# A change to a kernel

A Trainium2 kernel in raw Bass. Each change is traced through the code before it is run; then its result is given, and at the end why.

## The inputs

From the reference program:

~~~python
kernel_name = 'mk_lm_tower_d1_tok_ids768_r4_78b94b'
~~~

The reference program's inputs, by name, type and shape:

~~~text
x: int32 [16, 128]
mask_BS_i1_0: int32 [16, 128]
L0_tok_word_emb: float32 [50257, 192]
L0_tok_pos_emb: float32 [512, 192]
L0_tok_type_emb: float32 [2, 192]
L0_tok_ln_gamma: float32 [192]
L0_tok_ln_beta: float32 [192]
L0_attn_w_qkv: float32 [576, 192]
L0_attn_w_proj: float32 [192, 192]
L0_attn_b_proj: float32 [192]
L0_ffn_Wsc: float32 [192, 4]
L0_ffn_bsc: float32 [4]
L0_ffn_W1c: float32 [4, 192, 768]
L0_ffn_b1c: float32 [4, 768]
L0_ffn_W2c: float32 [4, 768, 192]
L0_ffn_b2c: float32 [4, 192]
L0_ffn_Wsu: float32 [192, 4]
L0_ffn_bsu: float32 [4]
L0_ffn_W1u: float32 [4, 192, 768]
L0_ffn_b1u: float32 [4, 768]
L0_ffn_W2u: float32 [4, 768, 192]
L0_ffn_b2u: float32 [4, 192]
~~~

## The kernel

This version passes the check below. Parts that the changes do not touch are left out, as marked.

~~~python
from contextlib import ExitStack
import concourse.bass as bass
from concourse import mybir
F32 = mybir.dt.float32
F16 = mybir.dt.float16
BF16 = mybir.dt.bfloat16
I32 = mybir.dt.int32
ALU = mybir.AluOpType
ACT = mybir.ActivationFunctionType
AX = mybir.AxisListType.X
ds = bass.ds
P = 128
SEQS = 16
NT = SEQS
N = NT * P
D = 192
# ... lines 17 to 25 left out
E = 4
CAP = N // E
TC = NT + E - 1
TU = (N - CAP) // P + E - 1
TT = TC + TU
EPS = 1e-5
XS = 2.0 ** 11
QS = 2.0 ** 4
VS = 2.0 ** -3
GS = 2.0 ** 6
UN = 1.0 / (XS * XS)
SCORE = HD ** -0.5 / (QS * QS)
TIE = 2.0 ** -28
LOWER = 1.0 - 2.0 ** -24
WE = 2 * F + FC * D
def upto(engine, semaphore, count):
    if not isinstance(count, int) or count > 0:
        engine.wait_ge(semaphore, count)
# ... lines 44 to 48 left out
def clip(count, most):
    return min(count, most) if isinstance(count, int) else count
def within(i, n):
    return not isinstance(i, int) or 0 <= i < n
def build(nc, ids, types, word, pos, type_emb, gamma, beta, wqkvp, b_proj,
          wr, br, wexp, b1, b2, xrows, prow_dram, out):
    with ExitStack() as ctx:
        def sb(name, shape, dt):
            return ctx.enter_context(nc.sbuf_tensor(name, shape, dt))
        def sem(name):
            return ctx.enter_context(nc.semaphore(name))
        ident = sb("ident", [P, P], F32)
        before = sb("before", [P, P], F16)
        ones = sb("ones", [P, P], F16)
        low_rows = sb("low_rows", [P, 1], F32)
# ... lines 64 to 70 stand in the diff
        ids_sb = sb("ids_sb", [P, NT + 1], I32)
        types_sb = sb("types_sb", [P, NT + 1], I32)
        types_f = sb("types_f", [P, NT + 1], F32)
        pos_sb = sb("pos_sb", [P, D], F32)
        ty = sb("ty", [P, 2, D], F32)
        gamma_sb = sb("gamma_sb", [P, D], F32)
        beta_sb = sb("beta_sb", [P, D], F32)
        bproj_sb = sb("bproj_sb", [P, D], F32)
        wr_sb = sb("wr_sb", [P, 2, 2 * E], F32)
        br_sb = sb("br_sb", [P, 2 * E], F32)
        b1_sb = sb("b1_sb", [P, 2 * E, FC], F32)
        b2_sb = sb("b2_sb", [P, 2 * E, D], F32)
        AC = 2 * QC + D + D
        w_hi = sb("w_hi", [P, AC], F16)
        w_lo = sb("w_lo", [P, AC], F16)
        w_mix = sb("w_mix", [P, AC], F16)
        w_tmp = sb("w_tmp", [P, AC], F16)
        stage = sb("stage", [P, 2, WE], F32)
        e_hi = sb("e_hi", [P, 2 * E, WE], F16)
        e_lo = sb("e_lo", [P, 2 * E, WE], F16)
# ... lines 91 to 102 left out
        t_hi = sb("t_hi", [P, 2 * DX], F16)
        t_lo = sb("t_lo", [P, 2 * DX], F16)
        q_low = sb("q_low", [P, QC], F16)
        q_sb = sb("q_sb", [P, 2, QC], F16)
        k_hi = sb("k_hi", [P, 2, QC], F16)
        k_lo = sb("k_lo", [P, 2, QC], F16)
# ... lines 109 to 127 left out
        pmax = sb("pmax", [P, R2], F32)
        eq = sb("eq", [P, R2, E], F32)
        seen = sb("seen", [P, 2, R2], F32)
        oh = sb("oh", [P, R2, E], F16)
        pm_rec = sb("pm_rec", [P, R2], F32)
        scale = sb("scale", [P, R2], F32)
        pm_c = sb("pm_c", [P, NT], F32)
        pmt = sb("pmt", [NT, P], F32)
        prow = sb("prow", [P, N], F32)
        crow = sb("crow", [P, N], F32)
        pml = sb("pml", [NT, P], F32)
        less = sb("less", [P, 2, N], F16)
# ... lines 140 to 142 left out
        ohx = sb("ohx", [P, NT + 1, E], F16)
        tot = sb("tot", [P, E], F32)
        tiles_i = sb("tiles_i", [P, E], I32)
        ends = sb("ends", [P, 3, 2 * E], F32)
        ge = sb("ge", [P, TC, E - 1], F32)
        tile_e = sb("tile_e", [P, TC], F32)
        pos2 = sb("pos2", [P, NT, E], F32)
        pos3 = sb("pos3", [P, NT, E], F32)
        slot = sb("slot", [P, NT], F32)
        slot_i = sb("slot_i", [P, NT], I32)
        slot_hi = sb("slot_hi", [P, NT], I32)
        slot_lo = sb("slot_lo", [P, NT], I32)
        slot_hf = sb("slot_hf", [P, NT], F32)
        slot_lf = sb("slot_lf", [P, NT], F32)
        valid = sb("valid", [P, NT], F32)
        tokv = sb("tokv", [P, NT], F32)
        scv = sb("scv", [P, NT], F32)
        st = stage[:, :, :].rearrange("p a n -> p (a n)")
        oh_s = st[:, 0:N // 2].bitcast(F16).rearrange("p (t s) -> p t s", t=NT)
        at0 = N // 2 + 3 * F
        oh_t = st[:, at0:at0 + NT * TC].rearrange("p (i t) -> p i t", i=NT)
        oh_m = st[:, at0 + NT * TC:at0 + 2 * NT * TC].bitcast(F16).rearrange("p (i a t) -> p i a t", i=NT, a=2)
        inv = sb("inv", [P, 2, TC], F32)
        empty = sb("empty", [P, TC], F32)
        out_f = sb("out_f", [P, TC], F32)
        experts = sb("experts", [1, TT], I32)
        idx_in = sb("idx_in", [P, TT], I32)
        idx_out = sb("idx_out", [P, TT], I32)
        slot_scale = sb("slot_scale", [P, TT], F32)
        now_in = sb("now_in", [P, 2, 1], I32)
        now_out = sb("now_out", [P, 2, 1], I32)
        act = st[:, N // 2:N // 2 + 2 * F].rearrange("p (a f) -> p a f", a=2)
        act_hi = st[:, N // 2 + 2 * F:N // 2 + 3 * F].bitcast(F16).rearrange("p (a f) -> p a f", a=2)
        act_lo = hs[:, 0:F].bitcast(F16).rearrange("p (a f) -> p a f", a=2)
        xg = hs[:, F:F + 2 * DX].rearrange("p (a d) -> p a d", a=2)
        xg_hi = hs[:, F + 2 * DX:F + 3 * DX].bitcast(F16).rearrange("p (a d) -> p a d", a=2)
        xg_lo = hs[:, F + 3 * DX:F + 4 * DX].bitcast(F16).rearrange("p (a d) -> p a d", a=2)
        yb = hs[:, F + 4 * DX:F + 4 * DX + D]
# ... lines 181 to 187 stand in the diff
        s_pm_st, s_pm_ld = [sem("s_pm_st0"), sem("s_pm_st1")], sem("s_pm_ld")
        s_gather, s_scatter = sem("s_gather"), sem("s_scatter")
        s_const, s_pconst, s_types, s_pt = sem("s_const"), sem("s_pconst"), sem("s_types"), sem("s_pt")
        s_dconst = sem("s_dconst")
        s_whi, s_wsplit, s_ehi, s_esplit = sem("s_whi"), sem("s_wsplit"), sem("s_ehi"), sem("s_esplit")
        s_warm = sem("s_warm")
        s_past_dve, s_past_pool, s_past_sp = sem("s_past_dve"), sem("s_past_pool"), sem("s_past_sp")
        s_tsel, s_e0 = sem("s_tsel"), sem("s_e0")
        s_st = [sem(f"s_st{n}") for n in range(3)]
        s_mv = [sem(f"s_mv{n}") for n in range(3)]
        s_ve = [sem(f"s_ve{n}") for n in range(3)]
# ... lines 199 to 202 left out
        s_Q, s_K, s_VY = sem("s_Q"), sem("s_K"), sem("s_VY")
        s_qlow, s_q, s_khi, s_klo = sem("s_qlow"), sem("s_q"), sem("s_khi"), sem("s_klo")
        s_v, s_h2 = sem("s_v"), sem("s_h2")
        s_S = [sem(f"s_S{r}") for r in range(RG)]
        s_max, s_nmax = sem("s_max"), sem("s_nmax")
        s_P = [sem(f"s_P{r}") for r in range(RG)]
        s_PT = [sem(f"s_PT{r}") for r in range(RG)]
        s_PTe = [sem(f"s_PTe{r}") for r in range(RG)]
        s_O, s_rd, s_att = sem("s_O"), sem("s_rd"), sem("s_att")
        s_xn2 = sem("s_xn2")
        s_X2, s_x2t, s_lg = sem("s_X2"), sem("s_x2t"), sem("s_lg")
# ... lines 214 to 220 stand in the diff
        s_XT, s_xhi, s_xlo = sem("s_XT"), sem("s_xhi"), sem("s_xlo")
        s_H = [sem("s_H0"), sem("s_H1")]
        s_g = [sem("s_g0"), sem("s_g1")]
        s_ghi, s_glo = sem("s_ghi"), sem("s_glo")
        s_Y, s_yb, s_y = sem("s_Y"), sem("s_yb"), sem("s_y")
        N_CONST = 8
        wide = lambda t: t.rearrange("p t d -> p (t d)")
        all_hi, all_lo = wide(e_hi[:, :, :]), wide(e_lo[:, :, :])
        def steps(engine, body):
            for i in range(-2, 5):
                body(i, i % 2)
            with engine.Fori(5, NT - 4, 2) as i:
                body(i, 1)
                body(i + 1, 0)
            for i in range(NT - 3, NT + 4):
                body(i, i % 2)
        def has_piece(i):
            return within(i, 4 * E)
        def piece_at(i, par, tensor):
# ... lines 240 to 246 stand in the diff
                    experts[0:1, ds(first, n)], engines=[looked_up], min_val=0, max_val=2 * E - 1,
                    skip_runtime_bounds_check_because="a count of E - 1 comparisons, plus 0 or E")[1]
            def one(t, **kw):
                e = (None, None)
                if looked_up and 0 <= t <= TT:
                    if t in (0, TC):
                        engine.wait_ge(s_route, 1 + (t == TC))
                    first = max(t - 1, 0)
                    found = lookup(first, min(t, TT - 1) - first + 1)
                    e = (found[0] if t > 0 else None, found[-1] if t < TT else None)
                body(t, t % 2, e, **kw)
            def two(t, **kw):
                e = lookup(t - 1, 3) if looked_up else (None, None, None)
                body(t, 0, e[0:2], **kw)
                body(t + 1, 1, e[1:3], **kw)
            for t in range(-2, 4):
                one(t, ranks=True)
            with engine.Fori(4, NT - 1, 2) as t:
                two(t, ranks=True)
            if NT - 1 in after:
                after[NT - 1]()
            for t in range(NT, TC + 1):
                one(t)
                if t in after:
                    after[t]()
            with engine.Fori(TC + 1, TT - 3, 2) as t:
                two(t)
            for t in range(TT - 2, TT + 2):
                one(t)
        block = ctx.enter_context(nc.Block())
        @block.sync
        def _(sp):
            sp.dma_start(ids_sb[:, 0:NT], ids).then_inc(s_ids, 16)
            sp.dma_start(types_sb[:, 0:NT], types).then_inc(s_emb, 16)
            sp.dma_start(wide(ty[:, :, :]), type_emb.broadcast_to([P, 2 * D])).then_inc(s_emb, 16)
            sp.dma_start(pos_sb[:, :], pos).then_inc(s_emb, 16)
            sp.dma_start(st[:, 0:AC], wqkvp[0]).then_inc(s_wqkv, 16)
            sp.dma_start(st[:, AC:2 * AC], wqkvp[1]).then_inc(s_wqkv, 16)
            sp.dma_start(gamma_sb[:, :], gamma.broadcast_to([P, D])).then_inc(s_small, 16)
            sp.dma_start(beta_sb[:, :], beta.broadcast_to([P, D])).then_inc(s_small, 16)
            sp.dma_start(bproj_sb[:, :], b_proj.broadcast_to([P, D])).then_inc(s_small, 16)
            sp.wait_ge(s_word, 16)
            sp.dma_start(wr_sb[:, :, :], wr).then_inc(s_biases, 16)
            sp.dma_start(br_sb[:, :], br.broadcast_to([P, 2 * E])).then_inc(s_biases, 16)
            sp.dma_start(b1_sb[:, :, :], b1).then_inc(s_biases, 16)
# ... lines 292 to 299 stand in the diff
                    alone(sp, s_past_sp)
                    load_piece(i + 1, 1 - par)
                if within(i - 2, NT):
                    b = i - 2
                    sp.wait_ge(s_h2, b + 1)
                    alone(sp, s_past_sp)
                    upto(sp, s_out0, 16 * b)
                    alone(sp, s_past_sp)
                    sp.dma_start(out[ds(b * P, P), :], h2[:, par, :]).then_inc(s_out0, 16)
                    sp.wait_ge(s_xn2, 2 * b + 2)
                    alone(sp, s_past_sp)
                    upto(sp, s_x, 16 * b)
# ... lines 312 to 317 stand in the diff
            for row, (source, ready, to) in enumerate(((pmt, s_pmt, prow), (pml, s_pml, crow))):
                sp.wait_ge(s_pm_st[row], 16)
                sp.dma_start(to[:, :], prow_dram[row:row + 1].broadcast_to([P, N])).then_inc(s_pm_ld, 16)
            sp.wait_ge(s_pm_ld, 32)
        @block.gpsimd
        def _(pool):
            pool.wait_ge(s_ids, 16)
            pool.memset(ids_sb[:, NT:], 0).then_inc(s_pconst, 1)
            pool.memset(types_sb[:, NT:], 0).then_inc(s_pconst, 1)
            pool.memset(minus_half[:, :], -0.5).then_inc(s_const, 1)
# ... lines 328 to 334 left out
            pool.affine_select(out=before[:, :], in_=ones[:, :], compare_op=ALU.is_gt, fill=0.0,
# ... lines 336 to 340 left out
            pool.wait_ge(s_emb, 16 * 3)
            pool.tensor_tensor(pos_sb[:, :], pos_sb[:, :], ty[:, 0, :], ALU.add).then_inc(s_pt, 1)
# ... lines 343 to 347 left out
            def embed(j, par):
                pool.tensor_tensor(we[:, par, :], ty[:, 1, :], types_f[:, ds(j, 1)].broadcast_to([P, D]),
                                   ALU.mult).then_inc(s_tsel, 1)
                pool.tensor_copy(now_in[:, par, :], ids_sb[:, ds(j, 1)]).then_inc(s_now_in, 1)
                pool.wait_ge(s_tsel, j + 1)
                pool.tensor_tensor(we[:, par, :], we[:, par, :], pos_sb[:, :], ALU.add).then_inc(s_e0, 1)
# ... lines 354 to 357 left out
                pool.indirect_dma_start(
                    out=we[:, par, :], out_offset=None, in_=word,
                    in_offset=bass.IndirectOffsetOnAxis(ap=now_in[:, par, :], axis=0),
                    compute_op=ALU.add).then_inc(s_word, 16)
            def rstd_of(n, count):
                pool.wait_ge(s_mv[n], count)
                alone(pool, s_past_pool)
                pool.tensor_scalar(vare[:, n, :], mv[:, n, 1:2], EPS, None, ALU.add).then_inc(s_ve[n], 1)
                if n > 0:
                    pool.tensor_scalar(mneg[:, n, :], mv[:, n, 0:1], -1.0, None, ALU.mult).then_inc(s_mneg[n], 1)
                pool.wait_ge(s_ve[n], count)
                pool.tensor_tensor(rstd[:, n, :], vare[:, n, :], minus_half[:, :], ALU.pow).then_inc(s_rs[n], 1)
            def centred(to, source, n, count, done):
                pool.wait_ge(s_rs[n], count)
                alone(pool, s_past_pool)
                pool.wait_ge(s_mneg[n], count)
                alone(pool, s_past_pool)
                for lo, at in ((0, 0), (P, D)):
                    pool.tensor_scalar(to[:, at:at + D - lo], source[:, lo:], mneg[:, n, :], rstd[:, n, :],
                                       ALU.add, ALU.mult).then_inc(done, 1)
            embed(0, 0)
            pool.wait_ge(s_word, 16)
            embed(1, 1)
            pool.wait_ge(s_small, 16 * 3)
            def body(i, par):
                j = i + 2
                if within(j, NT):
                    rstd_of(0, j + 1)
                    if within(j + 2, NT + 1):
                        pool.wait_ge(s_hg, j + 1)
                        alone(pool, s_past_pool)
                        pool.wait_ge(s_word, 16 * (j + 2))
# ... lines 390 to 395 left out
                    pool.tensor_tensor(wide(hb[:, ds(j % 4, 1), :]), h[:, par, :], bproj_sb[:, :],
                                       ALU.add).then_inc(s_hb, 1)
# ... lines 398 to 405 left out
            pool.iota(iota_s[:, :], pattern=[[1, P]], base=0, channel_multiplier=0,
                      allow_small_or_imprecise_dtypes=True).then_inc(s_const, 1)
            pool.iota(iota_t[:, :], pattern=[[1, TC]], base=0, channel_multiplier=0,
                      allow_small_or_imprecise_dtypes=True).then_inc(s_const, 1)
            pool.iota(token1[:, :], pattern=[[P, NT]], base=1, channel_multiplier=1,
                      allow_small_or_imprecise_dtypes=True).then_inc(s_const, 1)
            pool.affine_select(out=tie[:, :], in_=tie[:, :], compare_op=ALU.is_ge, fill=TIE,
                               base=0, pattern=[[-1, P]], channel_multiplier=1).then_inc(s_dconst, 1)
            pool.wait_ge(s_x, 16 * NT)
            pool.wait_ge(s_word, 16 * (NT + 1))
            pool.wait_ge(s_out0, 16 * NT)
            def tiles(t, par, e, ranks=False):
                g = t + 2
                if within(g, TT):
                    if isinstance(g, int) and g in (0, TC):
                        pool.wait_ge(s_route, 1 + (g == TC))
                    upto(pool, s_gather, 16 * g)
                    pool.tensor_copy(now_in[:, par, :], idx_in[:, ds(g, 1)]).then_inc(s_now_in, 1)
                    pool.wait_ge(s_now_in, NT + 1 + g + 1)
                    upto(pool, s_XT, g - 1)
                    alone(pool, s_past_pool)
                    pool.indirect_dma_start(
                        out=xg[:, par, :], out_offset=None, in_=xrows,
# ... lines 429 to 434 stand in the diff
                    pool.wait_ge(s_y, o + 1)
                    alone(pool, s_past_pool)
                    pool.indirect_dma_start(
                        out=out, out_offset=bass.IndirectOffsetOnAxis(ap=now_out[:, opar, :], axis=0),
                        in_=y[:, opar, :], in_offset=None, bounds_check=N - 1, oob_is_err=False,
                        compute_op=ALU.add).then_inc(s_scatter, 16)
            slot_steps(pool, tiles, {})
            pool.wait_ge(s_scatter, 16 * TT)
        @block.scalar
        def _(act_e):
            act_e.wait_ge(s_wqkv, 32)
            act_e.wait_ge(s_const, 5)
            act_e.activation(w_hi[:, :], st[:, 0:AC], ACT.Copy, scale=XS).then_inc(s_whi, 1)
            act_e.activation(w_tmp[:, :], st[:, AC:2 * AC], ACT.Copy, scale=low_rows[:, :]).then_inc(s_whi, 1)
# ... lines 449 to 451 left out
            def body(i, par):
                def exps(r):
                    if within(i, NT):
                        act_e.wait_ge(s_nmax, 2 * i + r // 2 + 1)
                        upto(act_e, s_PT[r], i)
                        for c in range(CH):
                            ins = act_e.activation(probs[:, r, c, :], bank[:, r, c * P:(c + 1) * P], ACT.Exp,
                                                   bias=negmax[:, r, c:c + 1], scale=SCORE)
# ... lines 460 to 471 left out
                if has_piece(i):
                    act_e.wait_ge(s_exp[par], 8 * (i - par) + 16)
                    to, (a, b) = piece_at(i, par, all_hi), piece_cols[par]
                    if par == 0:
                        act_e.activation(piece_at(i, par, all_hi)[:, 0:F], stage[:, 1, 0:F], ACT.Copy, scale=XS)
                        act_e.activation(piece_at(i, par, all_hi)[:, F:2 * F], stage[:, 1, F:2 * F], ACT.Copy,
                                         scale=low_rows[:, :]).then_inc(s_ehi, 1)
                    else:
                        act_e.activation(to, stage[:, 1, a:b], ACT.Copy, scale=XS).then_inc(s_ehi, 1)
                exps(0)
                exps(1)
                if within(i + 1, NT):
                    act_e.wait_ge(s_K, i + 2)
                    act_e.activation(k_hi[:, 1 - par, :], bank[:, T_BANK, 0:QC], ACT.Copy,
                                     scale=UN * QS).then_inc(s_khi, 1)
                exps(2)
                if within(i + 1, NT):
                    act_e.wait_ge(s_Q, i + 2)
                    upto(act_e, s_q, i + 1)
                    act_e.activation(q_low[:, :], bank[:, Q_BANK, 0:QC], ACT.Copy,
                                     scale=low_heads[:, :]).then_inc(s_qlow, 1)
# ... lines 493 to 496 left out
                if within(i + 2, NT + 3):
# ... lines 498 to 500 left out
                    act_e.activation(t_hi[:, lo:hi], bank[:, T_BANK, lo:hi], ACT.Copy, scale=XS).then_inc(s_Thi, 1)
                evac_pt(3)
            steps(act_e, body)
            act_e.wait_ge(s_r, 3)
            act_e.activation(ex[:, :, :], lg[:, :, :], ACT.Exp).then_inc(s_ex, 1)
            act_e.wait_ge(s_pmT, 1)
            act_e.activation(pmt[:, :], bank[0:NT, 2, 0:P], ACT.Copy).then_inc(s_pmt, 1)
            act_e.activation(q_low[0:1, 0:1], ident[0:1, 0:1], ACT.Gelu).then_inc(s_warm, 1)
            act_e.wait_ge(s_warm, 2)
            def tiles(t, par, e, ranks=False):
                def next_rows():
                    if within(t + 1, TT):
                        act_e.wait_ge(s_XT, t + 2)
                        upto(act_e, s_H[1], t)
                        act_e.activation(xg_hi[:, 1 - par, :], bank[:, 4, 0:DX], ACT.Copy, scale=XS).then_inc(s_xhi, 1)
# ... lines 516 to 521 stand in the diff
                    if within(t, TT):
                        upto(act_e, s_glo, t - 1)
                        for half in range(2):
                            act_e.wait_ge(s_H[half], t + 1)
                            for f in range(half * 3, half * 3 + 3):
                                ins = act_e.activation(
                                    act[:, par, f * P:(f + 1) * P],
                                    bank[:, 2 * par + half, (f % 3) * P:(f % 3 + 1) * P],
                                    ACT.Gelu, bias=b1_sb[:, ds(e[1], 1), f:f + 1].rearrange("p a b -> p (a b)"),
                                    scale=UN)
                            ins.then_inc(s_g[half], 1)
                        act_e.wait_ge(s_g[1], t + 1)
                        upto(act_e, s_Y, t - 1)
                        act_e.activation(act_hi[:, par, :], act[:, par, :], ACT.Copy, scale=GS).then_inc(s_ghi, 1)
                stages(next_rows, this_tile, late(t))
            slot_steps(act_e, tiles, {}, mybir.EngineType.Activation)
        @block.vector
        def _(dve):
            stt = dve.scalar_tensor_tensor
            dve.wait_ge(s_const, 5)
            dve.tensor_scalar(low_heads_i[:, :], low_heads_i[:, :], HD, None, ALU.bitwise_and).then_inc(s_r, 1)
            dve.wait_ge(s_r, 1)
            dve.memset(v_sb[:, :, :, HD:HD + 1], 1.0).then_inc(s_v, 1)
            dve.wait_ge(s_v, 1)
            dve.tensor_scalar(low_heads[:, :], low_heads_i[:, :], UN * QS / HD, None, ALU.mult).then_inc(s_dconst, 1)
            dve.wait_ge(s_whi, 1)
            stt(out=w_lo[:, :], in0=st[:, 0:AC], scalar=XS, in1=w_hi[:, :], op0=ALU.mult,
                op1=ALU.subtract).then_inc(s_wsplit, 1)
            dve.wait_ge(s_whi, 2)
            stt(out=w_mix[:, :], in0=st[:, AC:2 * AC], scalar=XS, in1=w_tmp[:, :], op0=ALU.mult,
                op1=ALU.subtract).then_inc(s_wsplit, 1)
            def bn_stats(n, source, ready, count):
                dve.wait_ge(ready, count)
                alone(dve, s_past_dve)
                dve.bn_stats(out=stats[:, n, :], in_=source).then_inc(s_st[n], 1)
            def bn_aggr(n, count, used, used_count):
                upto(dve, used, used_count)
                alone(dve, s_past_dve)
                dve.wait_ge(s_st[n], count)
                alone(dve, s_past_dve)
                dve.bn_aggr(out=mv[:, n, :], in_=stats[:, n, :]).then_inc(s_mv[n], 1)
            def body(i, par):
                j, k = i + 2, i + 1
                def maxima(r):
                    if within(i, NT):
                        dve.wait_ge(s_S[r], i + 1)
                        dve.tensor_reduce(rawmax[:, r, :], bank[:, r, 0:QC].rearrange("p (c k) -> p c k", c=CH),
                                          AX, ALU.max, negate=True).then_inc(s_max, 1)
                def scaled(r0, r1):
                    if within(i, NT):
                        dve.wait_ge(s_max, RG * i + r1)
                        upto(dve, s_P[r1 - 1], i)
                        dve.tensor_scalar(negmax[:, r0:r1, :], rawmax[:, r0:r1, :], SCORE, None,
                                          ALU.mult).then_inc(s_nmax, 1)
                if within(j, NT):
                    dve.wait_ge(s_mv[0], j + 1)
                    upto(dve, s_h, j)
                    stt(out=hg[:, :], in0=we[:, par, :], scalar=mv[:, 0, 0:1], in1=gamma_sb[:, :],
                        op0=ALU.subtract, op1=ALU.mult).then_inc(s_hg, 1)
                if within(i - 1, NT):
                    dve.wait_ge(s_O, i)
                    o = bank[:, Q_BANK, 0:HEADS * (HD + 1)].rearrange("p (h e) -> p h e", h=HEADS)
                    dve.reciprocal(rden[:, :, :], o[:, :, HD:HD + 1]).then_inc(s_rd, 1)
                if within(i - 1, NT):
                    dve.wait_ge(s_rd, i)
                    dve.wait_ge(s_T, i + 2)
                    for h0, at in ((0, 0), (P // HD, D)):
                        n = HEADS - h0
                        dve.tensor_tensor(att[:, at:at + n * HD].rearrange("p (h e) -> p h e", h=n),
                                          o[:, h0:HEADS, 0:HD], rden[:, h0:HEADS, :].broadcast_to([P, n, HD]),
                                          ALU.mult).then_inc(s_att, 1)
# ... lines 593 to 597 left out
                if within(j, NT):
# ... lines 599 to 602 left out
                    stt(out=h[:, par, :], in0=hg[:, :], scalar=rstd[:, 0, :], in1=beta_sb[:, :],
                        op0=ALU.mult, op1=ALU.add).then_inc(s_h, 1)
# ... lines 605 to 607 left out
                if within(k, NT):
                    upto(dve, s_S[RG - 1], k - 1)
                    dve.wait_ge(s_khi, k + 1)
                    stt(out=k_lo[:, 1 - par, :], in0=bank[:, T_BANK, 0:QC], scalar=UN * QS,
                        in1=k_hi[:, 1 - par, :], op0=ALU.mult, op1=ALU.subtract).then_inc(s_klo, 1)
                if within(j, NT):
                    bn_aggr(1, j + 1, s_xn, 2 * j)
                if within(k, NT):
                    dve.wait_ge(s_qlow, k + 1)
                    stt(out=q_sb[:, 1 - par, :], in0=bank[:, Q_BANK, 0:QC], scalar=UN * QS, in1=q_low[:, :],
                        op0=ALU.mult, op1=ALU.subtract).then_inc(s_q, 1)
                if within(k, NT + 5):
                    dve.wait_ge(s_VY, i + 2)
                if within(k, NT):
                    upto(dve, s_O, i)
                    dve.tensor_scalar(v_sb[:, 1 - par, :, 0:HD],
                                      bank[:, V_BANK, 0:D].rearrange("p (h e) -> p h e", h=HEADS),
                                      UN * VS, None, ALU.mult).then_inc(s_v, 1)
                if within(i - 2, NT):
# ... lines 627 to 629 left out
                    stt(out=h2[:, par, :], in0=bank[:, V_BANK, D:2 * D], scalar=UN / VS,
                        in1=wide(hb[:, ds((i - 2) % 4, 1), :]), op0=ALU.mult, op1=ALU.add).then_inc(s_h2, 1)
                if within(i - 4, NT):
                    dve.tensor_copy(wide(logits[:, ds(i - 4, 1), :]),
# ... lines 634 to 636 left out
                if has_piece(i):
                    dve.wait_ge(s_ehi, i + 1)
                    a, b = piece_cols[par]
                    stt(out=piece_at(i, par, all_lo), in0=stage[:, 1, a:b], scalar=XS,
                        in1=piece_at(i, par, all_hi), op0=ALU.mult, op1=ALU.subtract).then_inc(s_esplit, 1)
                if within(i - 2, NT):
                    bn_aggr(2, i - 1, s_xn2, 2 * (i - 2))
                if within(j + 1, NT):
                    bn_stats(0, we[:, 1 - par, :], s_word, 16 * (j + 2))
                if within(j, NT + 3):
                    dve.wait_ge(s_Thi, i + 3)
                    lo, hi = (0 if within(j, NT) else DX), (2 * DX if within(i - 1, NT) else DX)
                    stt(out=t_lo[:, lo:hi], in0=bank[:, T_BANK, lo:hi], scalar=XS, in1=t_hi[:, lo:hi],
                        op0=ALU.mult, op1=ALU.subtract).then_inc(s_Tlo, 1)
                if within(j + 1, NT):
                    bn_aggr(0, j + 2, s_rs[0], j + 1)
            dve.wait_ge(s_small, 16 * 3)
            bn_stats(0, we[:, 0, :], s_word, 16)
# ... lines 655 to 666 stand in the diff
                                  br_sb[:, :].unsqueeze(1).broadcast_to([P, NT, 2 * E]), ALU.add))
            dve.tensor_reduce(top[:, :], by_router, AX, ALU.max).then_inc(s_rd, 1)
            dve.wait_ge(s_rd, NT + 1)
            own(dve.tensor_tensor(lg[:, :, :], by_router, spread(top[:, :], R2), ALU.subtract))
            dve.wait_ge(s_ex, 1)
            own(dve.tensor_reduce(den[:, :], ex[:, :, :], AX, ALU.add))
            own(dve.reciprocal(rec[:, :], den[:, :]))
            own(dve.tensor_tensor(pr[:, :, :], ex[:, :, :], spread(rec[:, :], R2), ALU.mult))
            own(dve.tensor_reduce(pmax[:, :], pr[:, :, :], AX, ALU.max))
# ... lines 676 to 694 stand in the diff
            def route_in(u):
                if u == 0:
                    dve.tensor_copy(ohx[:, 0:NT, :], oh_r[:, :, 0, :]).then_inc(s_ohx, 1)
                    return
                dve.wait_ge(s_cnt, NT)
                own(dve.tensor_tensor(rank4[:, :, :], bank[:, 6, 0:NT * E].rearrange("p (i e) -> p i e", e=E),
                                      oh_r[:, :, 0, :], ALU.mult))
                own(dve.tensor_reduce(rank[:, :], rank4[:, :, :], AX, ALU.add))
                own(dve.tensor_scalar(dropped[:, :], rank[:, :], float(CAP), None, ALU.is_ge))
                dve.tensor_tensor(ohx[:, 0:NT, :], oh_r[:, :, 1, :], spread(dropped[:, :], NT),
# ... lines 705 to 710 stand in the diff
                own(dve.tensor_scalar(tiles_i[:, :], tiles_i[:, :], 7, None, ALU.logical_shift_right))
# ... lines 712 to 761 stand in the diff
                def next_rows():
                    if within(t + 1, TT):
                        dve.wait_ge(s_xhi, t + 2)
                        stt(out=xg_lo[:, 1 - par, :], in0=bank[:, 4, 0:DX], scalar=XS, in1=xg_hi[:, 1 - par, :],
                            op0=ALU.mult, op1=ALU.subtract).then_inc(s_xlo, 1)
                def this_tile():
                    if ranks and within(t, NT):
                        if isinstance(t, int) and t == 0:
                            dve.wait_ge(s_pm_ld, 32)
                            dve.wait_ge(s_dconst, 2)
                        block = ds(t * P, P)
# ... lines 773 to 779 left out
                        stt(out=less[:, par, block], in0=prow[:, block], scalar=pm_c[:, ds(t, 1)],
                            in1=tie[:, :], op0=ALU.subtract, op1=ALU.is_lt).then_inc(s_less, 1)
                    if within(t - 1, TT):
                        o = t - 1
                        dve.wait_ge(s_Y, o + 1)
                        upto(dve, s_y, o)
                        stt(out=yb[:, :], in0=bank[:, 5, 0:D], scalar=1.0 / (XS * GS),
                            in1=wide(b2_sb[:, ds(e[0], 1), :]), op0=ALU.mult, op1=ALU.add).then_inc(s_yb, 1)
                    if within(t, TT):
                        dve.wait_ge(s_ghi, t + 1)
                        upto(dve, s_Y, t - 1)
                        stt(out=act_lo[:, par, :], in0=act[:, par, :], scalar=GS, in1=act_hi[:, par, :],
                            op0=ALU.mult, op1=ALU.subtract).then_inc(s_glo, 1)
                stages(next_rows, this_tile, late(t))
# ... lines 794 to 803 stand in the diff
            pe.wait_ge(s_const, 5)
            pe.wait_ge(s_wsplit, 2)
            def transposed(b, at, rows):
                pe.transpose(bank[:, b, at:at + P], rows[:, 0:P], ident[:, :])
                return pe.transpose(bank[:, b, at + P:at + DX], rows[:, P:DX], ident[:, :])
            def five(out_ap, terms):
                for n, (lhs, rhs) in enumerate(terms):
                    ins = pe.matmul(out_ap, lhs, rhs, start=(n == 0), stop=(n == 4))
                return ins
            def parts(col, n):
                return w_hi[:, col:col + n], w_lo[:, col:col + n], w_mix[:, col:col + n]
            def body(i, par):
# ... lines 816 to 894 left out
                    upto(pe, s_klo, clip(i + 2, NT))
                    upto(pe, s_Tlo, i + 2)
                    if within(j, NT):
                        pe.wait_ge(s_xn, 2 * j + 2)
                        ins = transposed(T_BANK, 0, xn[:, par, :])
                    if within(i - 1, NT):
                        pe.wait_ge(s_att, 2 * i)
                        ins = transposed(T_BANK, DX, att[:, :])
                    ins.then_inc(s_T, 1)
                weighted(1)
# ... lines 905 to 911 stand in the diff
            def counts(u):
                pe.wait_ge(s_ohx, u + 1)
                at = bank[:, 7, 0:(NT + 1) * E]
                pe.matmul(at, before[:, :], ohx[:, :, :].rearrange("p i e -> p (i e)"), start=True, stop=False)
                for n in range(NT):
                    pe.matmul(bank[:, 7, (n + 1) * E:(NT + 1) * E], ones[:, :],
                              ohx[:, n:n + 1, :].broadcast_to([P, NT - n, E]), start=False, stop=False,
                              skip_group_check=True)
                ins = pe.matmul(at, ones[:, :], ohx[:, NT:, :].broadcast_to([P, NT + 1, E]), start=False, stop=True)
                ins.then_inc(s_pre, 1)
            def invert(u):
                n_t = TC if u == 0 else TU
                pe.wait_ge(s_perm, u + 1)
                at = bank[:, 7, 256:256 + 2 * n_t].rearrange("p (a t) -> p a t", a=2)
                for n in range(NT):
                    ins = pe.matmul(at, oh_s[:, n, :], oh_m[:, n, :, 0:n_t], start=(n == 0), stop=(n == NT - 1))
# ... lines 928 to 931 left out
            pe.wait_ge(s_route, 1)
            pe.wait_ge(s_pmt, 1)
            def tiles(t, par, e, ranks=False):
# ... lines 935 to 940 left out
                def this_tile():
                    if within(t, TT):
# ... lines 943 to 945 left out
                        for half in range(2):
                            upto(pe, s_g[half], t - 1)
                            for f in range(3 * half, 3 * half + 3):
                                def w(src, part, f=f):
                                    return wide(src[:, ds(e[1], 1), part * F + f * P:part * F + (f + 1) * P])
# ... lines 951 to 954 left out
                    if ranks and within(t - 1, NT):
                        b = t - 1
                        first = isinstance(b, int) and b == 0
                        pe.wait_ge(s_less, b + 1)
                        for n in range(NT):
                            ins = pe.matmul(bank[:, 6, n * E:(n + 1) * E], less[:, 1 - par, n * P:(n + 1) * P],
                                            wide(oh[:, ds(2 * b, 1), :]), start=(first and n == 0), stop=False,
                                            skip_group_check=True)
                        ins.then_inc(s_cnt, 1)
                    if within(t - 1, TT):
# ... lines 965 to 967 left out
                        for c in range(FC):
                            ah, al = act_hi[:, 1 - par, c * P:(c + 1) * P], act_lo[:, 1 - par, c * P:(c + 1) * P]
                            cols = slice(2 * F + c * D, 2 * F + (c + 1) * D)
                            wh, wl = wide(e_hi[:, ds(e[0], 1), cols]), wide(e_lo[:, ds(e[0], 1), cols])
# ... lines 972 to 976 left out
            def last_rank():
                b = NT - 1
                pe.wait_ge(s_less, b + 1)
                for n in range(NT):
                    ins = pe.matmul(bank[:, 6, n * E:(n + 1) * E], less[:, b % 2, n * P:(n + 1) * P],
                                    oh[:, 2 * b, :], start=False, stop=True, skip_group_check=True)
                ins.then_inc(s_cnt, 1)
                counts(1)
            slot_steps(pe, tiles, {NT - 1: last_rank, NT + 1: lambda: invert(1)}, mybir.EngineType.PE)
_ORDER = ["ids", "types", "word", "pos", "type_emb", "gamma", "beta", "wqkvp", "b_proj", "wr", "br",
          "wexp", "b1", "b2"]
def kernel(**inputs):
# ... lines 989 to 1017 left out
    laid["b2"] = np.concatenate([a["L0_ffn_b2c"], a["L0_ffn_b2u"]]).reshape(1, 2 * E * D)
# ... lines 1019 to 1024 left out
    args.append(nc.dram_tensor("xrows", (N, DX), mb.dt.float32).ap())
    args.append(nc.dram_tensor("prow_dram", (2, N), mb.dt.float32).ap())
    out = nc.dram_tensor("out_0", (N, D), mb.dt.float32, kind="ExternalOutput").ap()
# ... lines 1028 to 1030 left out
~~~

## The check

Each version is built for the chip and then run in the instruction-level simulator with its race detector on. The run must end, and the outputs must be finite and agree with the reference within bounds. A version can fail by a data race, a semaphore race, a deadlock, NaN or inf, wrong values, a read of memory that it has not written, or a refusal by the build. The simulator fills memory that was never written with NaN and refuses most reads of bytes that still belong to an earlier tile.

## Change 1, to the kernel above

~~~diff
--- before.py
+++ after.py
@@ -64,7 +64,7 @@
         low_heads_i = sb("low_heads_i", [P, 1], I32)
         low_heads = sb("low_heads", [P, 1], F32)
         minus_half = sb("minus_half", [P, 1], F32)
-        iota_s = sb("iota_s", [P, P], F16)
+        iota_s = sb("iota_s", [P, P], F32)
         iota_t = sb("iota_t", [P, TC], F32)
         token1 = sb("token1", [P, NT], F32)
         tie = sb("tie", [P, P], BF16)
@@ -181,7 +181,7 @@
         y = hs[:, F + 4 * DX + D:F + 4 * DX + 3 * D].rearrange("p (a d) -> p a d", a=2)
         bank = ctx.enter_context(nc.psum_tensor("bank", [P, 8, 512], F32))
         V_BANK, X2_BANK, T_BANK, Q_BANK = 4, 5, 6, 7
-        s_ids, s_emb, s_small, s_wqkv, s_biases = sem("s_ids"), sem("s_emb"), sem("s_small"), sem("s_wqkv"), sem("s_biases")
+        s_ids, s_emb, s_small, s_wqkv, s_biases, s_b2 = sem("s_ids"), sem("s_emb"), sem("s_small"), sem("s_wqkv"), sem("s_biases"), sem("s_b2")
         s_exp = [sem("s_exp0"), sem("s_exp1")]
         s_word = sem("s_word")
         s_out0, s_x = sem("s_out0"), sem("s_x")
@@ -214,7 +214,7 @@
         s_r = sem("s_r")
         s_ex = sem("s_ex")
         s_ohx, s_pre, s_perm, s_inv = sem("s_ohx"), sem("s_pre"), sem("s_perm"), sem("s_inv")
-        s_route = sem("s_route")
+        s_route, s_route_out = sem("s_route"), sem("s_route_out")
         s_pmc, s_pmT, s_pmt, s_pml = sem("s_pmc"), sem("s_pmT"), sem("s_pmt"), sem("s_pml")
         s_crow, s_lt, s_less, s_cnt = sem("s_crow"), sem("s_lt"), sem("s_less"), sem("s_cnt")
         s_now_in, s_now_out = sem("s_now_in"), sem("s_now_out")
@@ -240,7 +240,7 @@
             a, b = piece_cols[par]
             return tensor[:, ds((i - par) * (WE // 2) + a, b - a)]
         def late(t):
-            return isinstance(t, int) and t == TC - 1
+            return isinstance(t, int) and t in (0, TC - 1)
         def slot_steps(engine, body, after, looked_up=None):
             def lookup(first, n):
                 return nc.values_load_multi_w_load_instructions(
@@ -292,8 +292,8 @@
             def load_piece(i, par):
                 a, b = piece_cols[par]
                 sp.dma_start(stage[:, 1, a:b], piece_at(i, par, wexp)).then_inc(s_exp[par], 16)
+            sp.wait_ge(s_word, 16 * 2)
             load_piece(0, 0)
-            sp.dma_start(wide(b2_sb[:, :, :]), b2.broadcast_to([P, 2 * E * D])).then_inc(s_biases, 16)
             def body(i, par):
                 if has_piece(i + 1) and not (isinstance(i, int) and i < 0):
                     upto(sp, s_esplit, i)
@@ -312,6 +312,7 @@
                     alone(sp, s_past_sp)
                     sp.dma_start(xrows[ds(b * P, P), :], xn2[:, par, :]).then_inc(s_x, 16)
             steps(sp, body)
+            sp.dma_start(wide(b2_sb[:, :, :]), b2.broadcast_to([P, 2 * E * D])).then_inc(s_b2, 16)
             for row, (source, ready, to) in enumerate(((pmt, s_pmt, prow), (pml, s_pml, crow))):
                 sp.wait_ge(ready, 1)
                 sp.dma_start(prow_dram[row].rearrange("(i p) -> i p", p=P), source[:, :]).then_inc(s_pm_st[row], 16)
@@ -429,6 +430,8 @@
                         in_offset=bass.IndirectOffsetOnAxis(ap=now_in[:, par, :], axis=0)).then_inc(s_gather, 16)
                 o, opar = t - 2, par
                 if within(o, TT):
+                    if isinstance(o, int) and o in (0, TC):
+                        pool.wait_ge(s_route_out, 1 + (o == TC))
                     upto(pool, s_scatter, 16 * o)
                     pool.tensor_copy(now_out[:, opar, :], idx_out[:, ds(o, 1)]).then_inc(s_now_out, 1)
                     pool.wait_ge(s_now_out, o + 1)
@@ -516,6 +519,8 @@
                 def this_tile():
                     if within(t - 2, TT):
                         o = t - 2
+                        if isinstance(o, int) and o in (0, TC):
+                            act_e.wait_ge(s_route_out, 1 + (o == TC))
                         act_e.wait_ge(s_yb, o + 1)
                         upto(act_e, s_scatter, 16 * (o - 1))
                         act_e.activation(y[:, par, :], yb[:, :], ACT.Copy, scale=slot_scale[:, ds(o, 1)]).then_inc(s_y, 1)
@@ -655,12 +660,13 @@
             bn_aggr(0, 1, s_rs[0], 0)
             steps(dve, body)
             count = [1]
-            def own(ins):
-                count[0] += 1
-                ins.then_inc(s_r, 1)
+            def own(*written):
+                for ins in written:
+                    ins.then_inc(s_r, 1)
+                count[0] += len(written)
                 dve.wait_ge(s_r, count[0])
             dve.wait_ge(s_lg, NT)
-            dve.wait_ge(s_biases, 16 * 4)
+            dve.wait_ge(s_biases, 16 * 3)
             by_router = logits[:, :, :].rearrange("p i (r e) -> p (i r) e", r=2)
             spread = lambda t, n: t.unsqueeze(2).broadcast_to([P, n, E])
             own(dve.tensor_tensor(logits[:, :, :], logits[:, :, :],
@@ -676,19 +682,18 @@
             common = pmax[:, :].rearrange("p (i r) -> p i r", r=2)[:, :, 0]
             dve.tensor_copy(pm_c[:, :], common).then_inc(s_pmc, 1)
             own(dve.tensor_tensor(eq[:, :, :], pr[:, :, :], spread(pmax[:, :], R2), ALU.is_equal))
-            own(dve.tensor_copy(oh[:, :, 0], eq[:, :, 0]))
-            seen_at = eq[:, :, 0]
-            for e in range(1, E):
-                own(dve.tensor_tensor(oh[:, :, e], eq[:, :, e], seen_at, ALU.is_gt))
-                if e < E - 1:
-                    own(dve.tensor_tensor(seen[:, e % 2, :], eq[:, :, e], seen_at, ALU.max))
-                    seen_at = seen[:, e % 2, :]
+            own(dve.tensor_copy(oh[:, :, 0], eq[:, :, 0]),
+                dve.tensor_tensor(oh[:, :, 1], eq[:, :, 1], eq[:, :, 0], ALU.is_gt),
+                dve.tensor_tensor(seen[:, 0, :], eq[:, :, 1], eq[:, :, 0], ALU.max),
+                dve.reciprocal(pm_rec[:, :], pmax[:, :]))
+            own(dve.tensor_tensor(oh[:, :, 2], eq[:, :, 2], seen[:, 0, :], ALU.is_gt),
+                dve.tensor_tensor(seen[:, 1, :], eq[:, :, 2], seen[:, 0, :], ALU.max),
+                dve.tensor_tensor(scale[:, :], pmax[:, :], pm_rec[:, :], ALU.mult))
+            own(dve.tensor_tensor(oh[:, :, 3], eq[:, :, 3], seen[:, 1, :], ALU.is_gt),
+                dve.memset(ohx[:, NT, :], 0.0),
+                dve.memset(ends[:, :, 0:E], 0.0))
             dve.wait_ge(s_pmt, 1)
             dve.tensor_scalar(pml[:, :], pmt[:, :], LOWER, None, ALU.mult).then_inc(s_pml, 1)
-            own(dve.reciprocal(pm_rec[:, :], pmax[:, :]))
-            own(dve.tensor_tensor(scale[:, :], pmax[:, :], pm_rec[:, :], ALU.mult))
-            own(dve.memset(ohx[:, NT, :], 0.0))
-            own(dve.memset(ends[:, :, 0:E], 0.0))
             dve.wait_ge(s_const, N_CONST)
             oh_r = oh[:, :, :].rearrange("p (i r) e -> p i r e", r=2)
             scale_r = scale[:, :].rearrange("p (i r) -> p i r", r=2)
@@ -705,6 +710,10 @@
                                   ALU.mult).then_inc(s_ohx, 1)
             def route_tiles(u):
                 n_t, t0 = (TC, 0) if u == 0 else (TU, TC)
+                dve.wait_ge(s_ohx, u + 1)
+                own(dve.tensor_reduce(valid[:, :], ohx[:, 0:NT, :], AX, ALU.add))
+                own(dve.tensor_tensor(tokv[:, :], token1[:, :], valid[:, :], ALU.mult),
+                    dve.tensor_tensor(scv[:, :], scale_r[:, :, u], valid[:, :], ALU.mult))
                 dve.wait_ge(s_pre, u + 1)
                 own(dve.tensor_scalar(tot[:, :], bank[:, 7, NT * E:(NT + 1) * E], float(P - 1), None, ALU.add))
                 own(dve.tensor_copy(tiles_i[:, :], tot[:, :]))
@@ -712,50 +721,44 @@
                 own(dve.tensor_copy(ends[:, 0, E:], tiles_i[:, :]))
                 own(dve.tensor_tensor(ends[:, 1, E:], ends[:, 0, E:], ends[:, 0, E - 1:2 * E - 1], ALU.add))
                 own(dve.tensor_tensor(ends[:, 2, E:], ends[:, 1, E:], ends[:, 1, E - 2:2 * E - 2], ALU.add))
+                pre = bank[:, 7, 0:NT * E].rearrange("p (i e) -> p i e", e=E)
                 own(dve.tensor_tensor(ge[:, 0:n_t, :], iota_t[:, 0:n_t].unsqueeze(2).broadcast_to([P, n_t, E - 1]),
-                                      ends[:, 2, E:2 * E - 1].unsqueeze(1).broadcast_to([P, n_t, E - 1]), ALU.is_ge))
-                own(dve.tensor_reduce(tile_e[:, 0:n_t], ge[:, 0:n_t, :], AX, ALU.add))
-                own(dve.tensor_scalar(experts[0:1, t0:t0 + n_t], tile_e[0:1, 0:n_t], float(E * u), None, ALU.add))
-            def route_slots(u):
-                pre = bank[:, 7, 0:NT * E].rearrange("p (i e) -> p i e", e=E)
-                own(stt(out=pos2[:, :, :], in0=ends[:, 2, E - 1:2 * E - 1].unsqueeze(1).broadcast_to([P, NT, E]),
+                                      ends[:, 2, E:2 * E - 1].unsqueeze(1).broadcast_to([P, n_t, E - 1]), ALU.is_ge),
+                    stt(out=pos2[:, :, :], in0=ends[:, 2, E - 1:2 * E - 1].unsqueeze(1).broadcast_to([P, NT, E]),
                         scalar=float(P), in1=pre, op0=ALU.mult, op1=ALU.add))
-                own(dve.tensor_tensor(pos3[:, :, :], pos2[:, :, :], ohx[:, 0:NT, :], ALU.mult))
-                own(dve.tensor_reduce(slot[:, :], pos3[:, :, :], AX, ALU.add))
-                own(dve.tensor_reduce(valid[:, :], ohx[:, 0:NT, :], AX, ALU.add))
-                own(dve.tensor_copy(slot_i[:, :], slot[:, :]))
-                own(dve.tensor_scalar(slot_hi[:, :], slot_i[:, :], 7, None, ALU.logical_shift_right))
-                own(dve.tensor_scalar(slot_lo[:, :], slot_i[:, :], P - 1, None, ALU.bitwise_and))
-                own(dve.tensor_copy(slot_hf[:, :], slot_hi[:, :]))
-                own(dve.tensor_copy(slot_lf[:, :], slot_lo[:, :]))
-                own(dve.tensor_tensor(tokv[:, :], token1[:, :], valid[:, :], ALU.mult))
-                own(dve.tensor_tensor(scv[:, :], scale_r[:, :, u], valid[:, :], ALU.mult))
+                own(dve.tensor_reduce(tile_e[:, 0:n_t], ge[:, 0:n_t, :], AX, ALU.add),
+                    dve.tensor_tensor(pos3[:, :, :], pos2[:, :, :], ohx[:, 0:NT, :], ALU.mult))
+                own(dve.tensor_scalar(experts[0:1, t0:t0 + n_t], tile_e[0:1, 0:n_t], float(E * u), None, ALU.add),
+                    dve.tensor_reduce(slot[:, :], pos3[:, :, :], AX, ALU.add))
             def route_one_hots(u):
                 n_t = TC if u == 0 else TU
+                own(dve.tensor_copy(slot_i[:, :], slot[:, :]))
+                own(dve.tensor_scalar(slot_hi[:, :], slot_i[:, :], 7, None, ALU.logical_shift_right),
+                    dve.tensor_scalar(slot_lo[:, :], slot_i[:, :], P - 1, None, ALU.bitwise_and))
+                own(dve.tensor_copy(slot_hf[:, :], slot_hi[:, :]),
+                    dve.tensor_copy(slot_lf[:, :], slot_lo[:, :]))
                 own(dve.tensor_tensor(oh_t[:, :, 0:n_t], slot_hf[:, :].unsqueeze(2).broadcast_to([P, NT, n_t]),
-                                      iota_t[:, 0:n_t].unsqueeze(1).broadcast_to([P, NT, n_t]), ALU.is_equal))
-                own(dve.tensor_tensor(oh_m[:, :, 0, 0:n_t], oh_t[:, :, 0:n_t],
-                                      tokv[:, :].unsqueeze(2).broadcast_to([P, NT, n_t]), ALU.mult))
-                own(dve.tensor_tensor(oh_m[:, :, 1, 0:n_t], oh_t[:, :, 0:n_t],
-                                      scv[:, :].unsqueeze(2).broadcast_to([P, NT, n_t]), ALU.mult))
-                for n in range(NT):
-                    ins = dve.tensor_scalar(oh_s[:, n, :], iota_s[:, :], slot_lf[:, n:n + 1], None, ALU.is_equal)
+                                      iota_t[:, 0:n_t].unsqueeze(1).broadcast_to([P, NT, n_t]), ALU.is_equal),
+                    dve.tensor_tensor(oh_s[:, :, :], slot_lf[:, :].unsqueeze(2).broadcast_to([P, NT, P]),
+                                      iota_s[:, :].unsqueeze(1).broadcast_to([P, NT, P]), ALU.is_equal))
+                for a, value in enumerate((tokv, scv)):
+                    ins = dve.tensor_tensor(oh_m[:, :, a, 0:n_t], oh_t[:, :, 0:n_t],
+                                            value[:, :].unsqueeze(2).broadcast_to([P, NT, n_t]), ALU.mult)
                 ins.then_inc(s_perm, 1)
             def route_out(u):
                 n_t, t0 = (TC, 0) if u == 0 else (TU, TC)
                 dve.wait_ge(s_inv, u + 1)
                 own(dve.tensor_copy(inv[:, :, 0:n_t],
                                     bank[:, 7, 256:256 + 2 * n_t].rearrange("p (a t) -> p a t", a=2)))
-                own(dve.tensor_scalar(empty[:, 0:n_t], inv[:, 0, 0:n_t], 0.0, float(2 * N), ALU.is_equal, ALU.mult))
+                dve.tensor_scalar(idx_in[:, t0:t0 + n_t], inv[:, 0, 0:n_t], -1.0, 0.0, ALU.add,
+                                  ALU.max).then_inc(s_route, 1)
+                own(dve.tensor_scalar(empty[:, 0:n_t], inv[:, 0, 0:n_t], 0.0, float(2 * N), ALU.is_equal, ALU.mult),
+                    dve.tensor_copy(slot_scale[:, t0:t0 + n_t], inv[:, 1, 0:n_t]))
                 own(stt(out=out_f[:, 0:n_t], in0=inv[:, 0, 0:n_t], scalar=-1.0, in1=empty[:, 0:n_t],
                         op0=ALU.add, op1=ALU.add))
-                own(dve.tensor_copy(idx_out[:, t0:t0 + n_t], out_f[:, 0:n_t]))
-                own(dve.tensor_copy(slot_scale[:, t0:t0 + n_t], inv[:, 1, 0:n_t]))
-                dve.tensor_scalar(idx_in[:, t0:t0 + n_t], inv[:, 0, 0:n_t], -1.0, 0.0, ALU.add,
-                                  ALU.max).then_inc(s_route, 1)
+                dve.tensor_copy(idx_out[:, t0:t0 + n_t], out_f[:, 0:n_t]).then_inc(s_route_out, 1)
             route_in(0)
             route_tiles(0)
-            route_slots(0)
             route_one_hots(0)
             route_out(0)
             def tiles(t, par, e, ranks=False):
@@ -794,10 +797,8 @@
             def second_in():
                 route_in(1)
                 route_tiles(1)
-            def second_out():
-                route_one_hots(1)
-                route_out(1)
-            slot_steps(dve, tiles, {NT - 1: second_in, NT: lambda: route_slots(1), NT + 1: second_out},
+            dve.wait_ge(s_b2, 16)
+            slot_steps(dve, tiles, {NT - 1: second_in, NT: lambda: route_one_hots(1), NT + 1: lambda: route_out(1)},
                        mybir.EngineType.DVE)
         @block.tensor
         def _(pe):
@@ -905,7 +906,7 @@
                 transposes(3)
                 weighted(2)
                 weighted(3)
-            pe.wait_ge(s_biases, 16 * 4)
+            pe.wait_ge(s_biases, 16 * 3)
             steps(pe, body)
             pe.wait_ge(s_pmc, 1)
             pe.transpose(bank[0:NT, 2, 0:P], pm_c[:, :], ident[:, :]).then_inc(s_pmT, 1)
~~~

### Trace

1. Hunks in order.
   - `iota_s` goes from F16 to F32.
   - Semaphores `s_b2` and `s_route_out` are added.
   - `late` is true at t=0 as well as TC-1.
   - SP waits `s_word` 32 before `load_piece(0, 0)`. The b2 load moves after `steps(sp, body)` and onto `s_b2`.
   - Pool waits `s_route_out` before reading `idx_out`, and ACT before reading `slot_scale`.
   - `own` takes several instructions. The `s_biases` target drops to 48 on DVE and PE.
   - The one-hot, `pm_rec`, `scale` and memset chain is batched.
   - `route_slots` is dissolved into `route_tiles` and `route_one_hots`, and `oh_s` becomes one tensor_tensor.
   - `route_out` signals `s_route` early and `s_route_out` last.
   - The DVE hooks at NT and NT+1 change, with an `s_b2` wait before `slot_steps`.

2. Numbers: N=2048, CAP=512, TC=16+3=19, TU=12+3=15, TT=34. Activation tiles f run 0 to 5, so F=768 and FC=6, which gives WE=1536+1152=2688.

3. `iota_s` adds 256 bytes per partition. With the large buffers (among them `e_hi`/`e_lo` 86016 bytes, `stage` 21504, `prow`/`crow` 16384, `less` 8192) and the rest, the total still stays below the about 208 KiB that the Trainium skill's SBUF page gives as usable. The iota still increments `s_const`, and DVE waits `N_CONST` = 8 before routing.

4. Could SP's wait for `s_word` 32 close a cycle? The embeds need ids, types, pos and ty, all issued by SP earlier. Pool runs `embed(0, 0)`, waits 16, runs `embed(1, 1)`, and only then waits `s_small`, also issued earlier. A third embed follows `pool.wait_ge(s_word, 16 * (j + 2))` = 32 at j=0, so 32 means exactly two completed DMAs. No cycle shows in the printed lines.

5. `s_biases` now receives wr, br and b1: 3 × 16 = 48, equal to both waits. `b2_sb` is read in the printed code only by DVE's `yb` instruction, inside `slot_steps`, after `dve.wait_ge(s_b2, 16)`. SP issues that load right after its steps, before waiting for `s_pmt`, so nothing in slot_steps is needed for it.

6. `own(a, b)` issues both instructions, adds one increment to each, raises the count by two and waits for the total. `s_r` starts at 1, the logits add makes 2 and `lg` makes 3, so ACT's `wait_ge(s_r, 3)` keeps its meaning. `s_r` has one incrementing engine.

7. Dependencies inside the batches. `oh[...,0]`, `oh[...,1]`, `seen[0]` and `pm_rec` read only `eq` and `pmax`. The second batch reads `seen[0]` and `pm_rec`, both waited for. The third reads `seen[1]`, also waited for, and its memsets are independent. The values match the old loop: e=2 compares with max(eq0, eq1), and e=3 with that max eq2.

8. `route_tiles`: `valid` reads `ohx`, which `route_in` writes with an `s_ohx` increment. `dve.wait_ge(s_ohx, u + 1)` covers it. `tokv` and `scv` follow `valid` in a later `own`. `pos2` reads `ends[:, 2, ...]` after its own wait, and `pre` in bank 7 after `s_pre`. `ge` with `pos2`, `tile_e` with `pos3`, and `experts` with `slot` are independent pairs.

9. Could PE write bank 7 while DVE reads `pre`? PE's next bank 7 write is `invert(u)`, which waits `s_perm` u+1. That increment comes from the last `oh_m` instruction, issued after the own wait that covers `pos2`. The read is therefore over.

10. `oh_s` is float32 in, F16 out, shape [128,16,128]; its inputs are SBUF at partition 0, so no quadrant mismatch arises. It occupies st words 0..1024; `act` and `act_hi` run 1024..3328; `oh_t` 3328..3632; `oh_m` to 3936. At u=1 the tile loop's `act` writes do not touch these. PE's reads for u=0 ended before DVE passed `s_inv` 1. The own wait covers `oh_t` and `oh_s`; the second `oh_m` instruction increments `s_perm` behind the first on DVE, whose queue the Trainium skill's PSUM page calls strict FIFO.

11. `route_out`: `idx_in` signals `s_route` after the own wait on `inv`. The printed waiters on `s_route` need `experts`, already waited for in `route_tiles`, and `idx_in`. `slot_scale` and `idx_out` come later and need other protection.

12. The new wait fires at t=2 for o=0, since `one` gives an integer there. For o=TC=19, t is 21. The straight part stops at t=19, and `Fori(TC + 1, TT - 3, 2)` covers 20..31, so `isinstance(o, int)` is false and the value 2 is never waited for. Does column 19 race?

13. ACT at o=19 waits `s_yb` 20, which DVE raises at t=20. DVE ran `route_out(1)` after t=17 and waited for `slot_scale` in an `own`. That read is ordered.

14. Pool copies `idx_out[:, 19]` before its `s_y` wait for that tile. It first does `upto(pool, s_scatter, 16 * o)` with 304. Scatter 18 was issued only after `s_y` 19; ACT raised that after `s_yb` 19; DVE raised that at t=19, behind the `idx_out` copy at the end of `route_out(1)`. DVE's FIFO puts that copy first, so this chain replaces the silent wait.

15. `late(0)`: the body of `stages` is left out; the flag is taken to put `this_tile` ahead of `next_rows`. ACT then needs `s_H` 1 before `s_XT` 2. PE's H for tile 0 needs the `xg_hi`/`xg_lo` made at t=-1. DVE's `less` waits for `s_pm_ld`, which SP supplies without any tile, and `s_ghi` 1 comes from ACT's first tile. XT uses bank 4 and H uses banks 0..3. Whichever order PE takes at t=0, its tile 0 does not need `s_xhi` 2 or `s_xlo` 2, so nothing circular appears.

16. Second routing. After t=15 PE's `last_rank` supplies `s_cnt` 16; DVE's `route_in(1)` supplies `s_ohx` 2; `counts(1)` supplies `s_pre` 2. DVE builds one-hots after t=16, raising `s_perm` 2. PE's `invert(1)` after t=17 raises `s_inv` 2, which `route_out(1)` waits for after DVE's t=17. PE's t=17 needs `act_lo` of tile 16 and `xg_lo` of tile 17, both emitted at DVE's t=16. Lookups at t=19 wait `s_route` 2, already raised at 17.

17. Weighing: the riskiest access is Pool's read of `idx_out[:, 19]`, whose stated wait never fires. `upto(pool, s_scatter, 16 * o)` orders it through `s_y` and `s_yb`. The remaining doubt lies in left-out lines such as `stages`. The forecast is a pass.

Verdict before the run: it passes the check (chance of passing: 83 in 100).

### Result

The version passed the check.

## Why change 1 passed

A near version failed with a data race:

~~~text
RaceCondition: Single-core race (core 0)
READ(ohx) without proper synchronization with prior op WRITE(ohx) which is DVE instruction #412, but this READ is only synchronized with DVE instructions through #411.
Prior Instruction I-3419 : DVE TensorCopy wait:S[s_const]>=8 out=[dt.float16@ohx_set:[[68, 128], [1, 64]]] in=[dt.float16@oh_set:[[128, 128], [8, 16], [1, 4]]]  update:S[s_ohx]++1
Current Instruction I-3420 : DVE TensorReduce out=[dt.float32@valid_set:[[16, 128], [1, 16]]] in=[dt.float16@ohx_set:[[68, 128], [4, 16], [1, 4]]] op=AluOpType.add axis=AxisListType.X  update:S[s_r]++1
~~~

From that version to this one:

~~~diff
--- before.py
+++ after.py
@@ -693,4 +693,6 @@
                 dve.memset(ohx[:, NT, :], 0.0),
                 dve.memset(ends[:, :, 0:E], 0.0))
+            dve.wait_ge(s_pmt, 1)
+            dve.tensor_scalar(pml[:, :], pmt[:, :], LOWER, None, ALU.mult).then_inc(s_pml, 1)
             dve.wait_ge(s_const, N_CONST)
             oh_r = oh[:, :, :].rearrange("p (i r) e -> p i r e", r=2)
@@ -709,4 +711,5 @@
             def route_tiles(u):
                 n_t, t0 = (TC, 0) if u == 0 else (TU, TC)
+                dve.wait_ge(s_ohx, u + 1)
                 own(dve.tensor_reduce(valid[:, :], ohx[:, 0:NT, :], AX, ALU.add))
                 own(dve.tensor_tensor(tokv[:, :], token1[:, :], valid[:, :], ALU.mult),
~~~

The likeliest break is the new order in `route_tiles`. `own(dve.tensor_reduce(valid[:, :], ohx[:, 0:NT, :], AX, ALU.add))` now stands first and reads `ohx` straight after `route_in(u)` wrote it on the same engine. `route_in` signals that write only on `s_ohx`, not through `own`, so no `s_r` wait covers it. The line `dve.wait_ge(s_ohx, u + 1)` holds it: 1 for the first routing, 2 for the second.

The near version lacks that line. Its message names the pair: I-3419, TensorCopy into `ohx` with `S[s_ohx]++1`, and I-3420, TensorReduce into `valid`, ordered only through #411 while the write is #412. In the old kernel the reduce stood in `route_slots`, after `dve.wait_ge(s_pre, u + 1)`; PE raises that in `counts`, behind its own `s_ohx` wait.

The rule comes from the message, and the Trainium skill's VectorE page agrees: program order on the engine does not make a read after a write safe. That page measured stale columns when a copy of a tile's tail directly followed the write. The reduce here starts at the first column, so harm on a chip is possible, but it was not measured.

The near version also lacks the `pml` instruction, which SP's `s_pml` wait needs. The message does not concern it, and what its absence would do is not shown.

The trace in hindsight. Step 8 decided it: it quotes `dve.wait_ge(s_ohx, u + 1)` as the cover for the read of `ohx`, the pair in the near version's message. Recounted: `stage` ranges to 3936, 86016 bytes for `e_hi`/`e_lo`, `s_r` at 3 after `lg`, and 304 = 16 × 19 all hold.

Step 17 ranked Pool's read of `idx_out[:, 19]` as riskiest, though the near version broke at step 8's place. The result settles for the checker the chain of step 14 and the wait never issued for o=19. Step 15 rested on the left-out body of `stages`, with "the flag is taken"; step 4 rested partly on left-out Pool lines. The pass shows no deadlock there.

To carry over. When a vector instruction is moved ahead of a wait on another engine, check whether that wait also ordered a write by the vector engine itself, and find the semaphore wait that now covers the read.
